# A change to a kernel

A Trainium2 kernel in raw Bass. Each change is traced through the code before it is run; then its result is given, and at the end why.

## The inputs

From the reference program:

~~~python
kernel_name = 'mk_adj_resnorm_d4_adj_r2_f6f165'
~~~

The reference program's inputs, by name, type and shape:

~~~text
x: float32 [4096, 128]
adj: float32 [4096, 4096]
L0_gnn_W1: float32 [128, 128]
L0_gnn_f1: float32 [4096]
L0_gnn_W2: float32 [128, 128]
L0_gnn_f2: float32 [4096]
L1_gnn_beta: float32 [1]
L2_gnn_W_msg: float32 [128, 128]
L2_gnn_b_msg: float32 [128]
L2_gnn_W_ih: float32 [384, 128]
L2_gnn_W_hh: float32 [384, 128]
L2_gnn_b_ih: float32 [384]
L2_gnn_b_hh: float32 [384]
L3_gnn_W_self: float32 [128, 128]
L3_gnn_W_neigh: float32 [128, 128]
~~~

## The kernel

This version passes the check below. Parts that the changes do not touch are left out, as marked.

~~~python
from contextlib import ExitStack
import concourse.bass as bass
from concourse import mybir
ALU = mybir.AluOpType
ACT = mybir.ActivationFunctionType
AX = mybir.AxisListType
F32 = mybir.dt.float32
F32R = mybir.dt.float32r
I32 = mybir.dt.int32
RMAX = bass.bass_isa.ReduceOp.max
D = 128
BANK = 512
BPB = BANK // D
MASK = 1.0e9
COS_EPS = 1e-7
LN_EPS = 1e-5
TINY = 1e-30
PRODUCT_SAFE = 0.7
LOWEST = -3.4028234e38
EARLY = {"f1": None, "f2": None, "W1": D, "W2": D, "ident": D, "bm": 1, "bih": 3, "bhh": 3, "beta": 1}
LATE = {"WmT": D, "WihT": 3 * D, "WhhT": 3 * D, "Ws": D, "Wn": D}
def columns_of(names, NB):
    at, where = 0, {}
    for name, width in names.items():
        where[name] = (at, NB if width is None else width)
        at += where[name][1]
    return where, at
def build(nc, x_rows, adjT, adj, early, late, norms, out):
    N = adj.shape[0]
    NB = N // D
    BK = N // BANK
    HALF = N // 2
    HBK = BK // 2
    TILES = 2 * NB
    RING = 4
    SPLIT_ONCE = (16, NB + 3, NB + 6, NB + 9)
    KEPT = tuple(range(0, TILES, 16))
    CH = 1024
    NCH = N // CH
    NSB = NB // 2
    NBATCH = NB // 2
    LEAD = 4
    SCALE_STEPS = 8
    EARLY_LN = NB - 2 * BPB
    HIGH_BY_DVE = (1, 7, 11, 15)
    X_LOADS = ((0, 1), (1, HBK), (HBK, BK))
    GRU_AT = ((2, 5, 8, 11), (0, 2, 4, 6))
    NORM_AT = ((11, 17), (8, 12))
    HIGH_AT = ((15, 16, 21, 22), (12, 13, 16, 17))
    TURN_AT = (18, 20, 23, 25)
    SELF_AT = (20, 22, 25, 27)
    UNIT_AT, X1_AT = (13, 15, 18, 20), (25, 27)
    X2_LOW_AT = {4: 4, 5: 6, 6: 12, 7: 13}
    X1_BY_ACT, X2_BY_POOL = 2, 6
# ... lines 55 to 57 left out
    def gn(q, t):
        return q * TILES + t
    def is_kept(q, t):
        return q >= 4 and t in KEPT
    def is_split_once(q, t):
        return q < 4 and t in SPLIT_ONCE
# ... lines 64 to 70 left out
    with ExitStack() as ctx:
        def sb(name, shape, dt=F32):
            return ctx.enter_context(nc.sbuf_tensor(name, shape, dt))
        def sb_over(name, shape, dt, base):
            return nc.alloc_sbuf_tensor_at(name, shape, dt, offset=base)
        def next_base():
            return -(-nc.sbuf_base // 32) * 32
        def sem(name):
            return ctx.enter_context(nc.semaphore(name))
# ... lines 80 to 119 left out
        umax = sb("umax", [D, 2])
        flag = sb("flag", [D, 1], I32)
        bsum = sb("bsum", [D, 3])
        ps = ctx.enter_context(nc.psum_tensor("ps", [D, 8, BANK], F32))
        def p(name, a=0, b=None):
            t, (at, w) = (par, early_at[name]) if name in EARLY else (lpar, late_at[name])
            return t[:, at + a:at + (w if b is None else b)]
        def chunk(t, c):
            return t[:, c * BANK:(c + 1) * BANK]
        def block(t, b):
            return t[:, b * D:(b + 1) * D]
        ident = p("ident")
        kept_tile = [kept[:, n // 2, (n % 2) * HALF:(n % 2 + 1) * HALF] for n in range(len(KEPT))]
        rows_of = [row_over_aH, row_over_aL, kept[:, 2, :], kept[:, 3, :]]
# ... lines 134 to 143 left out
        S_BANKS, PT_BANKS, O_BANK, OT_BANK = (0, 2), (4, 5), 6, 7
# ... lines 145 to 148 left out
        BY_ACT = [k for k in range(NBATCH) if k not in HIGH_BY_DVE]
        def a_tiles(q, t):
            if is_split_once(q, t):
                i = SPLIT_ONCE.index(t)
                return onceH[i][:, :], onceL[i][:, :]
            slot = buf_place[q, t] % 2
            return aH[:, slot, :], aL[:, slot, :]
        def a_before(q, t):
            if is_split_once(q, t) or buf_place[q, t] < 2:
                return None
            return buf_tiles[buf_place[q, t] - 2]
        def a_source(q, t):
            if is_kept(q, t):
                return kept_tile[KEPT.index(t)]
            return raw[:, ring_place[q, t] % RING, :]
        def x_done(ln, c):
            by_act = [(1, i) for i in range(X1_BY_ACT)] + [(2, i) for i in range(X2_BY_POOL, BK)] + [(3, i) for i in range(BK)]
            by_pool = [(1, i) for i in range(X1_BY_ACT, BK)] + [(2, i) for i in range(X2_BY_POOL)]
            if (ln, c) in by_act:
                return x_by_act, by_act.index((ln, c)) + 1
            return x_by_pool, by_pool.index((ln, c)) + 1
# ... lines 170 to 184 left out
        t_ready = sem("t_ready")
        dve_step = sem("dve_step")
        rstd_ready = sem("rstd_ready")
        last_by_dve = sem("last_by_dve")
        last_by_act = sem("last_by_act")
        var_ready = sem("var_ready")
        root_ready = sem("root_ready")
        x_by_act = sem("x_by_act")
        x_by_pool = sem("x_by_pool")
        stats_ready = sem("stats_ready")
        unit_by_dve = sem("unit_by_dve")
        unit_by_pool = sem("unit_by_pool")
        unit_by_act = sem("unit_by_act")
        unitT_done = sem("unitT_done")
        unitH_ready = sem("unitH_ready")
        unitL_ready = sem("unitL_ready")
        unormT_done = sem("unormT_done")
        uT_ready = sem("uT_ready")
        u_written = sem("u_written")
        urow_landed = sem("urow_landed")
        umax_ready = sem("umax_ready")
        umax_all = sem("umax_all")
        half_landed = [sem(f"half_landed{i}") for i in range(4)]
        row_landed = [sem(f"row_landed{r}") for r in range(2)]
        deg_done = sem("deg_done")
        bias_ready = sem("bias_ready")
        bw_step = sem("bw_step")
        bw_ready = sem("bw_ready")
        s_ready = sem("s_ready")
        m_ready = sem("m_ready")
        max_ready = sem("max_ready")
        exp_done = sem("exp_done")
        pt_ready = sem("pt_ready")
        ptH_ready = sem("ptH_ready")
        ptH_own = sem("ptH_own")
        ptL_ready = sem("ptL_ready")
        pv_done = sem("pv_done")
        o_copied = sem("o_copied")
        o_turned = sem("o_turned")
        o_step = sem("o_step")
        o_done = sem("o_done")
        xT_done = sem("xT_done")
        xT_ready = sem("xT_ready")
# ... lines 228 to 248 left out
        def wait_bank(eng, q, b):
            h, j = divmod(b, HBK)
            if j == HBK - 1:
                eng.wait_ge(tile_used, q * TILES + (h + 1) * NB)
            else:
                eng.wait_ge(bank_done, (2 * q + h) * (HBK - 1) + j + 1)
        def masks_of_row(sbi, r):
            if sbi == 0:
                return max(n for n, at in enumerate(ORDER0) if at[0] == r) + 1
            return sbi * 2 * NCH + (r + 1) * NCH
        def mask_order(sbi, m):
            return ORDER0[m] if sbi == 0 else divmod(m, NCH)
        @block_ctx.sync
        def _(sp):
            adjT_tiles = adjT.rearrange("(b q) (h c) -> h b q c", q=D, h=2)
            adj_rows = adj.rearrange("(b q) c -> b q c", q=D)
            def load_kept(t):
                sp.dma_start(kept_tile[KEPT.index(t)], adjT_tiles[t // NB, t % NB]).then_inc(kept_landed[KEPT.index(t)], 16)
            def load_tile(q, t):
                s = ring_place[q, t]
                if s >= RING and (q, t) not in first_after_rows:
                    sp.wait_ge(aL_ready, splits_with[ring_tiles[s - RING]])
                sp.dma_start(raw[:, s % RING, :], adjT_tiles[t // NB, t % NB]).then_inc(tile_landed[s % RING], 16)
# ... lines 272 to 299 left out
            sp.wait_ge(urow_landed, 16)
            for sbi in range(1, NSB):
                for r in range(2):
                    sp.wait_ge(m_ready, masks_of_row(sbi - 1, r))
# ... lines 304 to 311 left out
            for n, at in enumerate(of_ring[RING:]):
                load_tile(*at)
                if n == 8:
                    sp.wait_ge(pv_done, NSB * NBATCH)
                    sp.dma_start(lpar[:], late).then_inc(late_landed, 16)
            out_blocks = out.rearrange("(b q) d -> q b d", q=D)
# ... lines 318 to 331 left out
        def _(pool):
            def normalise(ln, c):
                for b in range(c * BPB, (c + 1) * BPB):
                    t = block(xrow, b)
                    ins = pool.tensor_scalar(t, t, mean[:, b:b + 1], rstd[:, b:b + 1], ALU.subtract, ALU.mult)
                ins.then_inc(x_by_pool, 1)
            def low_of_x(split, c):
                pool.wait_ge(yH_ready, split * BK + c + 1)
                pool.wait_ge(yL_ready, split * BK + c)
                pool.tensor_tensor(chunk(yL, c), chunk(xrow, c), chunk(yH, c).bitcast(F32), ALU.subtract).then_inc(yL_ready, 1)
            def stage_unit(sbi, r):
                rb = sbi * 2 + r
                if sbi >= 1:
                    pool.wait_ge(s_ready, masks_of_row(sbi - 1, r))
                if rb > 0:
                    pool.wait_ge(bw_ready, rb)
                c = bass.ts(rb, D)
                pool.tensor_tensor(tmp, unitH[:, c].bitcast(F32), unitL[:, c].bitcast(F32), ALU.add).then_inc(bw_step, 1)
                pool.wait_ge(bw_step, rb * 3 + 1)
                pool.tensor_scalar(tmp, tmp, p("beta"), 0.0, ALU.mult, ALU.add).then_inc(bw_step, 1)
                pool.wait_ge(bw_step, rb * 3 + 2)
                pool.tensor_copy(wH[:, r, :], tmp).then_inc(bw_step, 1)
                pool.wait_ge(bw_step, rb * 3 + 3)
                pool.tensor_tensor(wL[:, r, :], tmp, wH[:, r, :].bitcast(F32), ALU.subtract).then_inc(bw_ready, 1)
            def mask_bias(r, h, nth):
                pool.wait_ge(deg_done, nth)
                t = rowbuf[:, r, h * HALF:(h + 1) * HALF]
                pool.tensor_scalar(t, t, -1.0, MASK, ALU.add, ALU.mult).then_inc(bias_ready, 1)
            pool.wait_ge(unitL_ready, 1)
            for r in range(2):
                stage_unit(0, r)
            pool.wait_ge(unit_by_act, HBK)
            pool.wait_ge(tile_used, 4 * TILES)
            for h in range(2):
                normalise(1, X1_BY_ACT + h)
                for r in range(2 - h):
                    mask_bias(r, h, 2 * h + r + 1)
            pool.wait_ge(umax_ready, 1)
            pool.partition_all_reduce(umax[:, 1:2], umax[:, 0:1], D, RMAX).then_inc(umax_all, 1)
            pool.wait_ge(rstd_ready, 2)
            pool.wait_ge(unitT_done, HBK)
            for i in range(BPB):
                b = (BK - 2) * BPB + i
                ins = pool.tensor_scalar(unit_rows[HBK - 2][:, i * D:(i + 1) * D], block(xrow, b),
                                         mean[:, b:b + 1], s3[:, 1, b:b + 1], ALU.subtract, ALU.mult)
            ins.then_inc(unit_by_pool, 1)
            mask_bias(1, 1, 4)
            pool.wait_ge(unit_by_dve, 2)
            pool.wait_ge(unit_by_pool, 1)
            pool.wait_ge(unit_by_act, HBK + 1)
            for c in range(X1_BY_ACT, BK):
                low_of_x(4, c)
                if c + 2 < BK:
                    normalise(1, c + 2)
            pool.wait_ge(unitL_ready, BK)
            for sbi in range(1, NSB):
                for r in range(2):
                    stage_unit(sbi, r)
                    for h in range(2):
                        mask_bias(r, h, (sbi * 2 + r) * 2 + h + 1)
            pool.wait_ge(rstd_ready, 3)
            for c in range(X2_BY_POOL):
                normalise(2, c)
                if c >= 2:
                    low_of_x(5, c - 2)
        @block_ctx.scalar
        def _(act):
            def split_high(q, t):
                if (q, t) not in splits_with:
                    return
                if not is_kept(q, t):
                    s = ring_place[q, t]
                    act.wait_ge(tile_landed[s % RING], 16 * (s // RING + 1))
                elif q == 4:
                    act.wait_ge(kept_landed[KEPT.index(t)], 16)
                before = a_before(q, t)
                if q == 4 and t < 2:
                    act.wait_ge(pt_ready, (NSB - 1) * NBATCH)
                elif before is not None:
                    act.wait_ge(aH_used, gn(*before) + 1)
                    act.wait_ge(aL_ready, splits_with[before])
                nc.scalar.activation(a_tiles(q, t)[0], a_source(q, t), ACT.Copy).then_inc(aH_ready, 1)
            def high(c, src):
                nc.scalar.activation(chunk(yH, c), src, ACT.Copy).then_inc(yH_ready, 1)
            def turned_sums(q, b, func=ACT.Copy):
                wait_bank(act, q, b)
                if q * BK + b >= HBK:
                    act.wait_ge(proj_done, q * BK + b - HBK + 1)
                nc.scalar.activation(turned[b % HBK], ps[:, b, :], func).then_inc(g_ready, 1)
            def high_of_filtered(q, c):
                act.wait_ge(z_ready, q * BK + c + 1)
                act.wait_ge(tile_used, q * TILES + NB + BPB * (c + 1))
                high(c, filtered[c % HBK])
            def high_of_x(ln, c):
                act.wait_ge(*x_done(ln, c))
                high(c, chunk(xrow, c))
            def normalise(c, done):
                for b in range(c * BPB, (c + 1) * BPB):
                    t = block(xrow, b)
                    ins = nc.scalar.activation(t, t, ACT.Identity, bias=shift[:, b:b + 1], scale=rstd[:, b:b + 1])
                ins.then_inc(done, 1)
            def unit(c):
                for i in range(BPB):
                    b = c * BPB + i
                    ins = nc.scalar.activation(unit_rows[c % HBK][:, i * D:(i + 1) * D], block(xrow, b), ACT.Identity,
                                               bias=ushift[:, b:b + 1], scale=s3[:, 1, b:b + 1])
                ins.then_inc(unit_by_act, 1)
            def root(n, lo, hi):
                w = slice(0, 2) if n < 2 else slice(0, 1)
                act.wait_ge(var_ready, n + 1)
                nc.scalar.activation(s2[:, w, lo:hi], s1[:, w, lo:hi], ACT.Sqrt).then_inc(root_ready, 1)
            def degrees(rb, h):
                sbi, r = divmod(rb, 2)
                if sbi == 0:
                    act.wait_ge(half_landed[2 * h + r], 16)
                elif h == 0:
                    act.wait_ge(row_landed[r], 16 * sbi)
                t = rowbuf[:, r, h * HALF:(h + 1) * HALF]
                nc.scalar.activation(t, t, ACT.Copy, accum_out=degp[:, bass.ds(rb, 1), h]).then_inc(deg_done, 1)
            def exponent(rb, slot, c):
                if c == 0:
                    act.wait_ge(max_ready, rb + 1)
                t = rows_of[slot][:, c * CH:(c + 1) * CH]
                nc.scalar.activation(t, t, ACT.Exp, bias=nmax[:, bass.ds(rb, 1)],
                                     accum_out=psums[:, bass.ds(rb, 1), c]).then_inc(exp_done, 1)
            def unit_high(c):
                act.wait_ge(unitT_done, c + 1)
                nc.scalar.activation(chunk(unitH, c), ps[:, c, :], ACT.Copy).then_inc(unitH_ready, 1)
# ... lines 460 to 478 left out
            for q in (1, 2, 3):
                for t in range(TILES):
# ... lines 481 to 490 left out
                    if q == 3:
                        if u == 11:
                            root(0, 0, NB // 2)
                        for c in range(HBK):
# ... lines 495 to 499 left out
                            if u == UNIT_AT[c] + 3:
                                if c == 0:
                                    act.wait_ge(tile_used, gn(3, SPLIT_ONCE[1]) + 1)
                                unit_high(c)
                        for c in range(X1_BY_ACT):
                            if u == X1_AT[c]:
                                normalise(c, x_by_act)
                            if u == X1_AT[c] + 3:
                                act.wait_ge(tile_used, gn(3, NB + BPB * (c + 1)))
                                high_of_x(1, c)
            for b in range(HBK, BK):
                turned_sums(3, b)
            degrees(0, 0)
            degrees(1, 0)
            degrees(0, 1)
            high_of_x(1, X1_BY_ACT)
            root(1, NB // 2, NB)
            act.wait_ge(unitT_done, HBK)
            act.wait_ge(rstd_ready, 2)
            unit(BK - 1)
            act.wait_ge(unormT_done, 1)
            nc.scalar.activation(uT, ps[0:NB, OT_BANK, 0:D], ACT.Copy).then_inc(uT_ready, 1)
            for c in range(HBK, BK):
                unit_high(c)
            degrees(1, 1)
            high_of_x(1, X1_BY_ACT + 1)
            def turned_high(sbi, k):
                n = sbi * NBATCH + k
                act.wait_ge(pt_ready, n + 1)
                if n >= 2:
                    act.wait_ge(pv_done, n - 1)
                nc.scalar.activation(ptH[:, k % 2, :], ps[:, PT_BANKS[k % 2], :], ACT.Copy).then_inc(ptH_ready, 1)
            def o_copy(sbi):
                act.wait_ge(pv_done, sbi * NBATCH + NBATCH)
                nc.scalar.activation(oT[:], ps[:, O_BANK, 0:2 * D], ACT.Copy).then_inc(o_copied, 1)
            def high_after_sums(c):
                act.wait_ge(pv_done, (NSB - 1) * NBATCH + 2 * c + 2)
                high_of_x(2, c)
            def super_block(sbi, parity, more, before):
                nxt = sbi + 1
                first_r0, first_r1 = 2 * NCH + 1 - LEAD, 4 * NCH + 1 - LEAD
                for k in range(NBATCH):
                    if k == 0 and before:
                        o_copy(sbi - 1)
                    if k not in HIGH_BY_DVE:
                        turned_high(sbi, k)
                    if k + NBATCH - first_r1 < NCH and before:
                        exponent(sbi * 2 + 1, 2 * parity + 1, k + NBATCH - first_r1)
                    if first_r0 <= k < first_r0 + NCH and more >= 1:
                        exponent(nxt * 2, 2 * (1 - parity), k - first_r0)
                    if k >= first_r1 and more >= 1:
                        exponent(nxt * 2 + 1, 2 * (1 - parity) + 1, k - first_r1)
                    if k in (1, 3) and more >= 1:
                        degrees(nxt * 2 + 1, k // 2)
                    if k in (9, 11) and more == 2:
                        degrees((nxt + 1) * 2, (k - 9) // 2)
                    if more == 1 and k == 2:
                        root(2, 0, EARLY_LN)
                    if more == 0 and k in (8, 10):
                        split_high(4, (k - 8) // 2)
                    if more == 0 and k >= 5 and k % 2 == 1:
                        high_after_sums((k - 5) // 2)
            for r in range(2):
                for c in range(NCH):
                    exponent(r, r, c)
                    if r == 0:
                        high_of_x(1, HBK + c)
                    if r == 1 and c >= 2:
                        degrees(2, c - 2)
            super_block(0, 0, 2, False)
            for sbi in range(1, NSB - 2):
                super_block(sbi, sbi % 2, 2, True)
            super_block(NSB - 2, 0, 1, True)
            super_block(NSB - 1, 1, 0, True)
            o_copy(NSB - 1)
            def x_turned(n, c):
                act.wait_ge(xT_done, n + 1)
                nc.scalar.activation(chunk(xT, c), ps[:, x_bank[n], :], ACT.Copy).then_inc(xT_ready, 1)
            def sums_out(c):
                wait_bank(act, 4, c)
                act.wait_ge(yL_ready, 5 * BK + c + 1)
                nc.scalar.activation(chunk(xrow, c), ps[:, c, :], ACT.Copy).then_inc(g_ready, 1)
            def message(c):
                act.wait_ge(msg_done, c + 1)
                if c >= 2:
                    act.wait_ge(in_done, c - 1)
                nc.scalar.activation(msg_s[c % 2], ps[:, gru_bank[c], :], ACT.Relu, bias=p("bm")).then_inc(msg_ready, 1)
            def gates(c):
# ... lines 588 to 603 left out
            def high_of_state(c):
                act.wait_ge(tile_used, 4 * TILES + NB + BPB * (c + 1))
                high_of_x(3, c)
            def gru_steps(h, u):
                if u in (1, 2):
# ... lines 609 to 616 left out
                for g in range(2):
                    if u == NORM_AT[h][g]:
                        root(4 + 2 * h + g, (h * HBK + 2 * g) * BPB, (h * HBK + 2 * g + 2) * BPB)
                    if u in (NORM_AT[h][g] + 2, NORM_AT[h][g] + 3):
                        c = h * HBK + 2 * g + u - NORM_AT[h][g] - 2
                        act.wait_ge(rstd_ready, 5 + 2 * h + g)
                        normalise(c, x_by_act)
                for i in range(HBK):
                    c = h * HBK + i
# ... lines 626 to 629 left out
            for t in range(2, TILES):
# ... lines 631 to 633 left out
                if t in (8, 10):
                    act.wait_ge(rstd_ready, 4)
                    normalise(X2_BY_POOL + (t - 8) // 2, x_by_act)
                if t in (11, 12):
                    high_after_sums(X2_BY_POOL + t - 11)
# ... lines 639 to 667 left out
        def _(dve):
            chain = [0]
            chunks_counted = [0]
            def count(ins):
                chain[0] += 1
                ins.then_inc(dve_step, 1)
            def link(ins):
                count(ins)
                dve.wait_ge(dve_step, chain[0])
            def split_low(q, t):
                if (q, t) not in splits_with:
                    return
                high, low = a_tiles(q, t)
                before = a_before(q, t)
                if q == 4 and t < 2:
                    dve.wait_ge(pt_ready, (NSB - 1) * NBATCH)
                elif before is not None:
                    dve.wait_ge(tile_used, gn(*before) + 1)
                dve.wait_ge(aH_ready, splits_with[q, t])
                dve.tensor_tensor(low, a_source(q, t), high.bitcast(F32), ALU.subtract).then_inc(aL_ready, 1)
            def low(split, c, src):
                dve.wait_ge(yH_ready, split * BK + c + 1)
                if c > 0:
                    dve.wait_ge(yL_ready, split * BK + c)
                dve.tensor_tensor(chunk(yL, c), src, chunk(yH, c).bitcast(F32), ALU.subtract).then_inc(yL_ready, 1)
            def filtered_rows(q, b):
                dve.wait_ge(proj_done, q * BK + b + 1)
                n = q * BK + b
                if n >= HBK:
                    dve.wait_ge(yL_ready, BK + n - HBK + 1)
                if q == 1:
                    dve.tensor_copy(filtered[b % HBK], ps[:, b, :]).then_inc(z_ready, 1)
                else:
                    filt = p("f1" if q == 0 else "f2", b * BPB, (b + 1) * BPB)
                    dve.tensor_tensor(filtered[b % HBK].rearrange("p (b d) -> p b d", d=D),
                                      ps[:, b, :].rearrange("p (b d) -> p b d", d=D),
                                      filt.unsqueeze(2).to_broadcast([D, BPB, D]), ALU.mult).then_inc(z_ready, 1)
            def bank_stats(c, value):
                dve.wait_ge(t_ready, value)
                for b in range(c * BPB, (c + 1) * BPB):
                    ins = dve.bn_stats(stats[:, b:b + 1, :], block(xrow, b))
                ins.then_inc(stats_ready, 1)
            def scale_step(i, nroot, value, lo, hi):
# ... lines 711 to 728 left out
                elif i == 2 and norms_too:
                    n2 = s1[:, 1, lo:hi]
                    link(dve.scalar_tensor_tensor(out=n2, in0=d, scalar=float(D), in1=raw_m2, op0=ALU.mult, op1=ALU.add))
                    dve.tensor_scalar(n2, n2, TINY, None, ALU.max)
                    dve.tensor_tensor(v, v, d, ALU.add).then_inc(var_ready, 1)
                elif i == 2:
# ... lines 735 to 741 left out
                elif i == 6:
                    count(dve.tensor_scalar(r, q, 0.5, None, ALU.mult))
                elif i == 7 and norms_too:
                    link(dve.reciprocal(q, r))
                    link(dve.tensor_tensor(unorm[:, lo:hi], s2[:, 0, lo:hi], s3[:, 1, lo:hi], ALU.mult))
                    dve.tensor_scalar(epsu[:, lo:hi], unorm[:, lo:hi], COS_EPS, None, ALU.mult)
                    dve.tensor_copy(rstd[:, lo:hi], s3[:, 0, lo:hi])
                    for to, by in ((shift, 0), (ushift, 1)):
# ... lines 750 to 752 left out
                elif i == 7:
                    link(dve.reciprocal(rstd[:, lo:hi], r))
                    dve.scalar_tensor_tensor(out=shift[:, lo:hi], in0=mean[:, lo:hi], scalar=-1.0, in1=rstd[:, lo:hi],
                                             op0=ALU.mult, op1=ALU.mult).then_inc(rstd_ready, 1)
            def turned_rows(c, q_done):
                dve.wait_ge(proj_done, q_done)
                dve.tensor_tensor(chunk(xrow, c), ps[:, c, :], chunk(xrow, c), ALU.add).then_inc(t_ready, 1)
            def unit_low(c):
                dve.wait_ge(unitH_ready, c + 1)
                dve.tensor_tensor(chunk(unitL, c), ps[:, c, :], chunk(unitH, c).bitcast(F32), ALU.subtract).then_inc(unitL_ready, 1)
            for q in range(4):
                for t in range(TILES):
# ... lines 765 to 780 left out
                    if q == 3:
# ... lines 782 to 791 left out
                        for c in range(HBK):
                            if u == UNIT_AT[c] + 4:
                                unit_low(c)
                        for c in range(X1_BY_ACT):
                            if u == X1_AT[c] + 4:
                                low(4, c, chunk(xrow, c))
            for c in range(HBK, BK):
                turned_rows(c, 3 * BK + c + 1)
                if c > HBK:
                    bank_stats(c - 1, c)
            bank_stats(BK - 1, BK)
            for i in range(SCALE_STEPS):
                scale_step(i, 1, BK, NB // 2, NB)
            dve.tensor_reduce(umax[:, 0:1], unorm[:], AX.X, ALU.max).then_inc(umax_ready, 1)
            dve.wait_ge(rstd_ready, 2)
            dve.wait_ge(unitT_done, HBK)
            for c in (HBK, HBK + 1):
                for i in range(BPB):
                    b = c * BPB + i
                    ins = dve.tensor_scalar(unit_rows[c % HBK][:, i * D:(i + 1) * D], block(xrow, b),
                                            mean[:, b:b + 1], s3[:, 1, b:b + 1], ALU.subtract, ALU.mult)
                ins.then_inc(unit_by_dve, 1)
            dve.wait_ge(umax_all, 1)
            link(dve.tensor_scalar(flag[:], umax[:, 1:2], PRODUCT_SAFE, None, ALU.is_gt))
            small_norms = dve.value_load(flag[0:1, 0:1], min_val=0, max_val=1)
            def mask_chunk(sbi, m):
                r, c = mask_order(sbi, m)
                rb, n = sbi * 2 + r, sbi * 2 * NCH + m
                row = rows_of[2 * (sbi % 2) + r]
                with dve.If(small_norms > 0):
                    dve.wait_ge(s_ready, n + 1)
                    dve.wait_ge(urow_landed, 16)
                    corr = row[:, c * CH:(c + 1) * CH]
                    dve.tensor_scalar(corr, xT[:, c * CH:(c + 1) * CH], epsu[:, rb:rb + 1], 1.0, ALU.mult, ALU.add)
                    dve.drain()
                    dve.reciprocal(corr, corr)
                    dve.drain()
                    dve.tensor_tensor(S2[m % 2], S2[m % 2], corr, ALU.mult)
                    dve.drain()
                dve.wait_ge(s_ready, n + 1)
                if sbi == 0 and m % 2 == 0:
                    dve.wait_ge(bias_ready, m // 2 + 1)
                elif c in (0, NCH // 2):
                    dve.wait_ge(bias_ready, rb * 2 + c // (NCH // 2) + 1)
                dve.tensor_tensor_reduce(row[:, c * CH:(c + 1) * CH], S2[m % 2], rowbuf[:, r, c * CH:(c + 1) * CH],
                                         1.0, LOWEST, ALU.add, ALU.max, cmax[:, r, c:c + 1]).then_inc(m_ready, 1)
                if c == NCH - 1:
                    dve.wait_ge(m_ready, n + 1)
                    dve.tensor_reduce(nmax[:, rb:rb + 1], cmax[:, r, :], AX.X, ALU.max, negate=True).then_inc(max_ready, 1)
            def turned_low(sbi, k):
                if k in HIGH_BY_DVE:
                    own = HIGH_BY_DVE.index(k)
                    dve.wait_ge(pt_ready, sbi * NBATCH + k + 1)
                    if sbi * NBATCH + k >= 2:
                        dve.wait_ge(pv_done, sbi * NBATCH + (k - 1))
                    dve.tensor_copy(ptH[:, k % 2, :], ps[:, PT_BANKS[k % 2], :]).then_inc(ptH_own, 1)
                    dve.wait_ge(ptH_own, sbi * len(HIGH_BY_DVE) + (own + 1))
                else:
                    dve.wait_ge(ptH_ready, sbi * len(BY_ACT) + (BY_ACT.index(k) + 1))
                dve.tensor_tensor(ptL[:, k % 2, :], ps[:, PT_BANKS[k % 2], :], ptH[:, k % 2, :].bitcast(F32),
                                  ALU.subtract).then_inc(ptL_ready, 1)
            def o_rows(sbi):
                rows = bass.ds(sbi * 2, 2)
                dve.wait_ge(o_turned, sbi + 1)
                dve.tensor_reduce(rsum[:], psums[:, rows, :], AX.X, ALU.add).then_inc(o_step, 1)
                dve.wait_ge(o_step, sbi * 2 + 1)
                dve.reciprocal(rsum[:], rsum[:]).then_inc(o_step, 1)
                dve.wait_ge(o_step, sbi * 2 + 2)
                for r in range(2):
                    b = sbi * 2 + r
                    t = xrow[:, bass.ts(b, D)]
                    ins = dve.scalar_tensor_tensor(out=t, in0=ps[:, OT_BANK, r * D:(r + 1) * D], scalar=rsum[:, r:r + 1],
                                                   in1=t, op0=ALU.mult, op1=ALU.add)
                ins.then_inc(o_done, 1)
            def o_stats(sbi):
                dve.wait_ge(o_done, sbi + 1)
                for r in range(2):
                    b = sbi * 2 + r
                    dve.bn_stats(stats[:, bass.ds(b, 1), :], xrow[:, bass.ts(b, D)]).then_inc(stats_ready, 1)
            def super_block(sbi, more, before):
                for k in range(NBATCH):
                    m = (k + LEAD - 2) // 2
                    if k % 2 == 0 and m < 2 * NCH and more >= 1:
                        mask_chunk(sbi + 1, m)
                    if k % 2 == 0 and m >= 2 * NCH and more == 2:
                        mask_chunk(sbi + 2, m - 2 * NCH)
                    turned_low(sbi, k)
                    if k == 5 and before:
                        o_rows(sbi - 1)
                    if k == 9 and before:
                        o_stats(sbi - 1)
                    if more == 1 and k == 0:
                        for i in range(3):
                            scale_step(i, 2, BK + EARLY_LN, 0, EARLY_LN)
                    if more == 1 and k == 4:
                        for i in range(3, SCALE_STEPS):
                            scale_step(i, 2, BK + EARLY_LN, 0, EARLY_LN)
                    if more == 0 and k in (9, 12):
                        split_low(4, (k - 9) // 3)
# ... lines 891 to 895 left out
            super_block(0, 2, False)
            for sbi in range(1, NSB - 2):
                super_block(sbi, 2, True)
            super_block(NSB - 2, 1, True)
            super_block(NSB - 1, 0, True)
            def gru_argument(c):
                narg = chunk(xrow, c)
                dve.wait_ge(r_ready, c + 1)
                dve.wait_ge(hn_done, c + 1)
                dve.scalar_tensor_tensor(out=narg, in0=ps[:, gru_bank[c] + 3, :], scalar=p("bhh", 2, 3), in1=r_s[c % 2],
                                         op0=ALU.add, op1=ALU.mult).then_inc(hn_used, 1)
                dve.wait_ge(hn_used, c + 1)
                dve.wait_ge(in_done, c + 1)
                dve.tensor_tensor(narg, narg, ps[:, gru_bank[c], :], ALU.add).then_inc(narg_ready, 1)
            def gru_mix(c):
                ng, zg = n_s[c % 2], z_s[c % 2]
                dve.wait_ge(zg_ready, c + 1)
                dve.scalar_tensor_tensor(out=zg, in0=zg, scalar=1.0, in1=chunk(xT, c), op0=ALU.add,
                                         op1=ALU.mult).then_inc(carried_ready, 1)
                dve.wait_ge(rest_ready, c + 1)
                dve.wait_ge(n_ready, c + 1)
                dve.tensor_tensor(ng, ng, rest_s[c % 2], ALU.mult).then_inc(mix_step, 1)
                dve.wait_ge(mix_step, c + 1)
                dve.wait_ge(carried_ready, c + 1)
                dve.tensor_tensor(ng, ng, zg, ALU.add).then_inc(gru_ready, 1)
            def gru_rows(c):
                dve.wait_ge(gruT_done, c + 1)
                dve.wait_ge(n_ready, c + 1)
                dve.tensor_copy(chunk(xrow, c), ps[:, gru_bank[c] + 3, :]).then_inc(t_ready, 1)
            def residual(c):
                dve.wait_ge(self_done, c + 1)
                dve.wait_ge(yL_ready, 6 * BK + c + 1)
                t = chunk(xrow, c)
                dve.tensor_tensor(t, t, ps[:, self_bank[c], :], ALU.add).then_inc(sum_ready, 1)
# ... lines 930 to 974 left out
            def last_rows(c):
                dve.wait_ge(proj_done, 4 * BK + c + 1)
                dve.wait_ge(sum_ready, c + 1)
                for i in range(BPB):
                    b = c * BPB + i
                    t = block(xrow, b)
                    ins = dve.scalar_tensor_tensor(out=t, in0=ps[:, c, i * D:(i + 1) * D], scalar=rdeg[:, b:b + 1], in1=t,
                                                   op0=ALU.mult, op1=ALU.add)
                ins.then_inc(t_ready, 1)
# ... lines 984 to 1013 left out
        def _(pe):
# ... lines 1015 to 1038 left out
            def banks_free(q, h):
                if q < 4:
                    pe.wait_ge(z_ready, (q - 1) * BK + (h + 1) * HBK)
                elif q == 4 and h == 0:
                    pe.wait_ge(m_ready, NB * NCH)
                elif q == 4:
                    pe.wait_ge(xT_ready, BK)
                    pe.wait_ge(o_done, NSB)
                else:
                    pe.wait_ge(sum_ready, (h + 1) * HBK)
                    pe.wait_ge(t_ready, BK + (h + 1) * HBK)
            def project(q, b, weights):
                pe.wait_ge(g_ready, q * BK + b + 1)
                for i in range(BPB):
                    o, t = ps[:, b, i * D:(i + 1) * D], turned[b % HBK][:, i * D:(i + 1) * D]
                    if weights is None:
                        ins = pe.transpose(o, t, ident)
                    else:
                        ins = pe.matmul(o, t, weights, start=True, stop=True)
                ins.then_inc(proj_done, 1)
            def unit_turn(c):
                for i in range(BPB):
                    ins = pe.transpose(ps[:, c, i * D:(i + 1) * D], unit_rows[c % HBK][:, i * D:(i + 1) * D], ident)
                ins.then_inc(unitT_done, 1)
# ... lines 1063 to 1079 left out
            def scores(sbi, q):
                m, j = divmod(q, CH // BANK)
                r, c = mask_order(sbi, m)
                if j == 0:
                    if c == 0:
                        pe.wait_ge(bw_ready, sbi * 2 + (r + 1))
                    if sbi * 2 * NCH + m >= 2:
                        pe.wait_ge(m_ready, sbi * (2 * NCH) + (m - 1))
                if sbi == 0:
                    pe.wait_ge(unitL_ready, c * (CH // BANK) + j + 1)
                o = ps[:, S_BANKS[m % 2] + j, :]
                col = slice(c * CH + j * BANK, c * CH + (j + 1) * BANK)
                pe.matmul(o, wH[:, r, :], unitH[:, col], start=True, stop=False)
                pe.matmul(o, wH[:, r, :], unitL[:, col], start=False, stop=False)
                ins = pe.matmul(o, wL[:, r, :], unitH[:, col], start=False, stop=True)
                if j == CH // BANK - 1:
                    ins.then_inc(s_ready, 1)
            def turn_batch(sbi, k, first):
                n = sbi * NBATCH + k
                if k % (NBATCH // NCH) == 0:
                    pe.wait_ge(exp_done, sbi * (2 * NCH) + (NCH + k // (NBATCH // NCH) + 1))
                if not first:
                    pe.wait_ge(ptL_ready, n - 1)
                for a in range(2):
                    for r in range(2):
                        j = 2 * k + a
                        ins = pe.transpose(ps[:, PT_BANKS[k % 2], (2 * a + r) * D:(2 * a + r + 1) * D],
                                           rows_of[2 * (sbi % 2) + r][:, j * D:(j + 1) * D], ident)
                ins.then_inc(pt_ready, 1)
            def sum_batch(sbi, k, before):
                n = sbi * NBATCH + k
                if k == 0 and before:
                    pe.wait_ge(o_copied, sbi)
                pe.wait_ge(ptL_ready, n + 1)
                if not before and k % 2 == 0:
                    pe.wait_ge(yL_ready, 4 * BK + k // 2 + 1)
                o = ps[:, O_BANK, 0:2 * D]
                for a in range(2):
                    j = 2 * k + a
# ... lines 1119 to 1123 left out
            def turn_sums(sbi, first):
                pe.wait_ge(o_copied, sbi + 1)
                if first:
                    pe.wait_ge(uT_ready, 1)
                else:
                    pe.wait_ge(o_done, sbi)
                for r in range(2):
                    ins = pe.transpose(ps[:, OT_BANK, r * D:(r + 1) * D], oT[:, r * D:(r + 1) * D], ident)
                ins.then_inc(o_turned, 1)
            def super_block(sbi, more, before, second=False):
                for k in range(NBATCH):
                    turn_batch(sbi, k, not before and k < 2)
                    if k < NBATCH - LEAD and more >= 1:
                        scores(sbi + 1, k + LEAD)
                    if k >= NBATCH - LEAD and more == 2:
                        scores(sbi + 2, k - NBATCH + LEAD)
                    if k >= 1:
                        sum_batch(sbi, k - 1, before)
                    if k == 2 and before:
                        turn_sums(sbi - 1, second)
                sum_batch(sbi, NBATCH - 1, before)
            for q in range(HBK):
                project(3, HBK + q, None)
                scores(0, q)
            pe.wait_ge(umax_ready, 1)
            pe.wait_ge(t_ready, BK)
            pe.transpose(ps[0:NB, OT_BANK, 0:D], unorm[:], ident).then_inc(unormT_done, 1)
            pe.wait_ge(unit_by_dve, 1)
            unit_turn(HBK)
            pe.wait_ge(unit_by_dve, 2)
            unit_turn(HBK + 1)
            pe.wait_ge(unit_by_pool, 1)
            unit_turn(HBK + 2)
            pe.wait_ge(unit_by_act, HBK + 1)
            pe.wait_ge(uT_ready, 1)
            unit_turn(HBK + 3)
            for q in range(HBK, NBATCH):
                scores(0, q)
            for q in range(LEAD):
                scores(1, q)
            super_block(0, 2, False)
            super_block(1, 2, True, True)
            for sbi in range(2, NSB - 2):
                super_block(sbi, 2, True)
            super_block(NSB - 2, 1, True)
            super_block(NSB - 1, 0, True)
            def turn_chunk(n, c):
                pe.wait_ge(*x_done(n // BK + 2, c))
                if n >= 2:
                    pe.wait_ge(xT_ready, n - 1)
                if n >= BK:
                    pe.wait_ge(narg_ready, (c // HBK + 1) * HBK)
                    pe.wait_ge(r_ready, (c // HBK + 1) * HBK)
                for i in range(BPB):
                    ins = pe.transpose(ps[:, x_bank[n], i * D:(i + 1) * D], block(xrow, c * BPB + i), ident)
                ins.then_inc(xT_done, 1)
            def message(c):
                pe.wait_ge(g_ready, 4 * BK + c + 1)
                if c >= 1:
                    pe.wait_ge(narg_ready, c)
                pe.matmul(ps[:, gru_bank[c], :], p("WmT"), chunk(xrow, c), start=True, stop=True).then_inc(msg_done, 1)
            def gate(bank, wi, wh, c):
                pe.matmul(ps[:, bank, :], p("WhhT")[:, wh], chunk(xT, c), start=True, stop=False)
                return pe.matmul(ps[:, bank, :], p("WihT")[:, wi], msg_s[c % 2], start=False, stop=True)
            R, Z, NG = (slice(i * D, (i + 1) * D) for i in range(3))
# ... lines 1189 to 1202 left out
            def gru_turn(c):
                pe.wait_ge(gru_ready, c + 1)
                pe.wait_ge(hn_used, c + 1)
                for i in range(BPB):
                    ins = pe.transpose(ps[:, gru_bank[c] + 3, i * D:(i + 1) * D], n_s[c % 2][:, i * D:(i + 1) * D], ident)
                ins.then_inc(gruT_done, 1)
            def own_share(c):
                pe.wait_ge(xT_ready, BK + c + 1)
                pe.wait_ge(zg_ready, (c // HBK + 1) * HBK)
                pe.wait_ge(t_ready, BK + (c // HBK + 1) * HBK)
                if c % HBK >= 2:
                    pe.wait_ge(sum_ready, c - 1)
                for i in range(BPB):
                    ins = pe.matmul(ps[:, self_bank[c], i * D:(i + 1) * D], chunk(xT, c)[:, i * D:(i + 1) * D], p("Ws"), start=True, stop=True)
                ins.then_inc(self_done, 1)
# ... lines 1218 to 1232 left out
            def last_share(b):
                pe.wait_ge(g_ready, 5 * BK + b + 1)
                for i in range(BPB):
                    ins = pe.matmul(ps[:, b, i * D:(i + 1) * D], gathered[b % HBK][:, i * D:(i + 1) * D], p("Wn"), start=True, stop=True)
                ins.then_inc(proj_done, 1)
            for t in range(TILES):
                tile(4, t)
                if t == 1:
                    turn_sums(NSB - 1, False)
                if 6 <= t < 6 + 2 * BK and t % 2 == 0:
                    turn_chunk((t - 6) // 2, (t - 6) // 2)
# ... lines 1244 to 1256 left out
NAMES = ("x_rows", "adjT", "adj", "early", "late")
def kernel(x, adj, L0_gnn_W1, L0_gnn_f1, L0_gnn_W2, L0_gnn_f2, L1_gnn_beta, L2_gnn_W_msg, L2_gnn_b_msg, L2_gnn_W_ih,
# ... lines 1259 to 1263 left out
    N = x.shape[0]
    NB = N // D
    def columns(v, n):
        return np.asarray(v).reshape(n, D).T
# ... lines 1268 to 1279 left out
    args = [nc.dram_tensor(n, arrays[n].shape, F32, kind="ExternalInput").ap() for n in NAMES]
    out = nc.dram_tensor("out", (N, D), F32, kind="ExternalOutput").ap()
    norms = nc.dram_tensor("norms", (N // D, D), F32, kind="Internal").ap()
# ... lines 1283 to 1286 left out
~~~

## The check

Each version is built for the chip and then run in the instruction-level simulator with its race detector on. The run must end, and the outputs must be finite and agree with the reference within bounds. A version can fail by a data race, a semaphore race, a deadlock, NaN or inf, wrong values, a read of memory that it has not written, or a refusal by the build. The simulator fills memory that was never written with NaN and refuses most reads of bytes that still belong to an earlier tile.

## Change 1, to the kernel above

~~~diff
--- before.py
+++ after.py
@@ -203,6 +203,7 @@
         u_written = sem("u_written")
         urow_landed = sem("urow_landed")
         umax_ready = sem("umax_ready")
+        umaxT_done = sem("umaxT_done")
         umax_all = sem("umax_all")
         half_landed = [sem(f"half_landed{i}") for i in range(4)]
         row_landed = [sem(f"row_landed{r}") for r in range(2)]
@@ -362,12 +363,10 @@
                 stage_unit(0, r)
             pool.wait_ge(unit_by_act, HBK)
             pool.wait_ge(tile_used, 4 * TILES)
-            for h in range(2):
-                normalise(1, X1_BY_ACT + h)
-                for r in range(2 - h):
-                    mask_bias(r, h, 2 * h + r + 1)
-            pool.wait_ge(umax_ready, 1)
-            pool.partition_all_reduce(umax[:, 1:2], umax[:, 0:1], D, RMAX).then_inc(umax_all, 1)
+            normalise(1, X1_BY_ACT)
+            mask_bias(0, 0, 1)
+            mask_bias(1, 0, 2)
+            normalise(1, X1_BY_ACT + 1)
             pool.wait_ge(rstd_ready, 2)
             pool.wait_ge(unitT_done, HBK)
             for i in range(BPB):
@@ -375,16 +374,28 @@
                 ins = pool.tensor_scalar(unit_rows[HBK - 2][:, i * D:(i + 1) * D], block(xrow, b),
                                          mean[:, b:b + 1], s3[:, 1, b:b + 1], ALU.subtract, ALU.mult)
             ins.then_inc(unit_by_pool, 1)
+            mask_bias(0, 1, 3)
             mask_bias(1, 1, 4)
             pool.wait_ge(unit_by_dve, 2)
             pool.wait_ge(unit_by_pool, 1)
             pool.wait_ge(unit_by_act, HBK + 1)
-            for c in range(X1_BY_ACT, BK):
+            normalise(1, HBK)
+            low_of_x(4, X1_BY_ACT)
+            pool.wait_ge(unitL_ready, BK)
+            stage_unit(1, 0)
+            normalise(1, HBK + 1)
+            low_of_x(4, X1_BY_ACT + 1)
+            stage_unit(1, 1)
+            for h in range(2):
+                mask_bias(0, h, 5 + h)
+            normalise(1, HBK + 2)
+            normalise(1, HBK + 3)
+            for c in range(HBK, BK):
                 low_of_x(4, c)
-                if c + 2 < BK:
-                    normalise(1, c + 2)
-            pool.wait_ge(unitL_ready, BK)
-            for sbi in range(1, NSB):
+                if c == HBK + 1:
+                    for h in range(2):
+                        mask_bias(1, h, 7 + h)
+            for sbi in range(2, NSB):
                 for r in range(2):
                     stage_unit(sbi, r)
                     for h in range(2):
@@ -553,6 +564,8 @@
                         degrees(nxt * 2 + 1, k // 2)
                     if k in (9, 11) and more == 2:
                         degrees((nxt + 1) * 2, (k - 9) // 2)
+                    if not before and k < 2 * HBK and k % 2 == 1:
+                        high_of_x(1, HBK + k // 2)
                     if more == 1 and k == 2:
                         root(2, 0, EARLY_LN)
                     if more == 0 and k in (8, 10):
@@ -562,8 +575,6 @@
             for r in range(2):
                 for c in range(NCH):
                     exponent(r, r, c)
-                    if r == 0:
-                        high_of_x(1, HBK + c)
                     if r == 1 and c >= 2:
                         degrees(2, c - 2)
             super_block(0, 0, 2, False)
@@ -811,8 +822,10 @@
                     ins = dve.tensor_scalar(unit_rows[c % HBK][:, i * D:(i + 1) * D], block(xrow, b),
                                             mean[:, b:b + 1], s3[:, 1, b:b + 1], ALU.subtract, ALU.mult)
                 ins.then_inc(unit_by_dve, 1)
+            dve.wait_ge(umaxT_done, 1)
+            dve.tensor_reduce(umax[0:1, 1:2], ps[0:1, O_BANK, 0:D], AX.X, ALU.max).then_inc(umax_all, 1)
             dve.wait_ge(umax_all, 1)
-            link(dve.tensor_scalar(flag[:], umax[:, 1:2], PRODUCT_SAFE, None, ALU.is_gt))
+            link(dve.tensor_scalar(flag[0:1, :], umax[0:1, 1:2], PRODUCT_SAFE, None, ALU.is_gt))
             small_norms = dve.value_load(flag[0:1, 0:1], min_val=0, max_val=1)
             def mask_chunk(sbi, m):
                 r, c = mask_order(sbi, m)
@@ -1147,12 +1160,14 @@
                 scores(0, q)
             pe.wait_ge(umax_ready, 1)
             pe.wait_ge(t_ready, BK)
+            pe.transpose(ps[0:1, O_BANK, 0:D], umax[:, 0:1], ident).then_inc(umaxT_done, 1)
             pe.transpose(ps[0:NB, OT_BANK, 0:D], unorm[:], ident).then_inc(unormT_done, 1)
             pe.wait_ge(unit_by_dve, 1)
             unit_turn(HBK)
             pe.wait_ge(unit_by_dve, 2)
             unit_turn(HBK + 1)
             pe.wait_ge(unit_by_pool, 1)
+            pe.wait_ge(umax_all, 1)
             unit_turn(HBK + 2)
             pe.wait_ge(unit_by_act, HBK + 1)
             pe.wait_ge(uT_ready, 1)
~~~

### Trace

1. Hunks.
 - A new semaphore `umaxT_done`.
 - Pool, early part: the loop is unrolled, `mask_bias(0, 1, 3)` moves later, and the wait on `umax_ready` goes with the `partition_all_reduce`.
 - Pool, middle: `normalise(1, 4..7)`, `low_of_x(4, 2..7)`, `stage_unit(1, r)` and the four mask biases of super-block 1 are re-ordered. The general loop starts at 2.
 - ACT: `high_of_x(1, 4..7)` moves from the first exponents into `super_block(0)`, at k = 1, 3, 5, 7.
 - DVE: a `tensor_reduce` of `ps[0:1, O_BANK, 0:D]` into `umax[0:1, 1:2]`, and `flag` shrinks to partition 0.
 - PE: a transpose of `umax[:, 0:1]` into bank 6, and a wait on `umax_all` before `unit_turn(HBK + 2)`.

2. Sizes. Four entries in `UNIT_AT` go with `HBK` = 4. So BK = 8, N = 4096, NB = 32, TILES = 64, NCH = 4, NSB = 16, NBATCH = 16. One more semaphore joins the list.

3. Is the new transpose legal? Its input is [128, 1], its output [1, 128] fp32 in PSUM, its identity [128, 128]. It has the form of the neighbouring `pe.transpose(ps[0:NB, OT_BANK, 0:D], unorm[:], ident)`. The output is 512 bytes of one bank, starting at partition 0. The Trainium skill's TensorE page gives `out = in.T @ identity`, which yields a row of the 128 per-partition maxima. Legal.

4. Is bank 6 free at that point? It last held `project(3, 6, None)`, read by `turned_rows(6, ...)`. The transpose comes after `pe.wait_ge(t_ready, BK)`, so all eight `turned_rows` are complete. The scores issued so far use banks 0 to 3. The next writer of bank 6 is `unit_turn(6)`, now behind `pe.wait_ge(umax_all, 1)`, which fires when the DVE read completes. Meanwhile PE writes banks 7, 4 and 5, and ACT reads 7 and then 4 and 5. Nothing else touches bank 6 in that window.

5. Does that handshake cycle? DVE raises `umax_ready`, waits `rstd_ready` 2 and `unitT_done` 4, writes units 4 and 5, then waits `umaxT_done`. PE needs only `umax_ready` and `t_ready` 8 for the transpose, and `unit_by_dve` 1 and 2 for turns 4 and 5. DVE then reduces and raises `umax_all`, and PE does turn 6. Each wait points backward.

6. `flag`. The reduce writes `umax[0:1, 1:2]`. `dve.wait_ge(umax_all, 1)` orders the same-engine read, and `link` waits before `value_load(flag[0:1, 0:1])`. Only partition 0 is read and partition 0 is written. The reduce takes one PSUM input on VectorE and writes SBUF. `umax_all` has one incrementer in the printed code, now DVE. The maximum over 128 per-partition maxima is the same global value.

7. Which waits left the Pool? Only `umax_ready`. The unit of chunk 6 reads `mean` and `s3` behind `rstd_ready` 2. `normalise(1, 4)` reads `rstd` after `unit_by_dve` 2 as well, raised by DVE after its scale steps. `normalise(1, 4..7)` overwrites `xrow` chunks whose raw values the units read. All four follow `unit_by_dve` 2, `unit_by_pool` 1 and `unit_by_act` 5, so no unit still reads them.

8. Mask-bias order. Before: (0,0), (1,0), (0,1), (1,1), with deg counts 1 to 4. After: the same order and counts. ACT runs `degrees(0,0)`, `(1,0)`, `(0,1)`, `(1,1)`, which matches. For super-block 1 the old formula `(sbi * 2 + r) * 2 + h + 1` gives 5, 6 and 7, 8; the new literals `5 + h` and `7 + h` agree.

9. `x_done` counts. The Pool's list is (1,2)..(1,7), then (2,0), (2,1). The new order of normalise calls is 2, 3, 4, 5, 6, 7, so each count still means its chunk. `yH_ready` on ACT: chunks 0 to 3, then 4 to 7 in `super_block(0)`, before any split-5 increment. `yL_ready`: low 2, 3, 4..7 ascending, each waiting on the previous count.

10. Can the Pool stall before super-block 0? `low_of_x(4, 2)` needs yH 35, from `high_of_x(1, 2)`, which needs only `normalise(1, 2)`. `unitL_ready` 8 needs turns 4 to 7, `unit_high` on ACT, and DVE work in left-out lines. Mask chunks of super-block 0 need at most bias 4, already issued. `stage_unit(1, 0)` and `(1, 1)` wait at most for `s_ready` 8. Scores of m = 7 wait `m_ready` 6, served by biases 1 to 3. `low_of_x(4, 3)` between them needs yH 36, from ACT after `degrees(1, 1)`. ORDER0 is left out, but its counts are unchanged.

11. `mask_bias(0, h, 5 + h)` needs `deg_done` 5 and 6, from `degrees(2, c - 2)` beside `exponent(1, 2)` and `(1, 3)`. These need `max_ready` 2, so masks 0 to 7. DVE does those before `mask_chunk(1, 0)`, which needs bias 5. No circle.

12. Now the risky stretch. The Pool's `low_of_x(4, 4)` needs yH 37 from ACT at k = 1, and `low_of_x(4, 5)` needs yH 38 at k = 3. Only then do biases 7 and 8 come. Who needs bias 7? DVE at k = 6, m = 4, order (1, 0), rb = 3: 3*2+0+1 = 7. Does ACT reach k = 3 without DVE k = 6? `turned_high(0, 3)` needs `pt_ready` 4 and `pv_done` 2. PE's turn 3 needs `ptL_ready` 2, DVE k = 1. `sum_batch(0, 1)` at PE k = 2 needs `ptL_ready` 2. Scores at PE k = 2 (q = 6, m = 3) need `m_ready` 10, which is `mask_chunk(1, 1)` at DVE k = 0. All are earlier. `degrees(3, 0)` and `(3, 1)` stand before the highs in the same k, so deg 7 and 8 exist.

13. Middle and end. ACT k = 5 runs `exponent(2, ...)` first and needs `max_ready` 3, from `mask_chunk(1, 3)` at DVE k = 4; that needs `s_ready` 12, scores q = 7 at PE k = 3. Then high 6; high 7 comes at k = 7. PE consumers: `sum_batch(0, 8)` at k = 9 needs yL 37, and `sum_batch(0, 14)` at k = 15 needs yL 40. Both come after ACT k = 7. The Pool then does `stage_unit(2, 0)`, needing `s_ready` 12, for scores at PE k = 12. `mask_bias` of super-block 2, row 0, needs deg 9 and 10 from ACT k = 9 and 11; DVE wants bias 9 at k = 14. No cycle here either.

14. Later `xrow` writes. `o_rows(sbi)` adds into blocks 2*sbi and 2*sbi+1. Chunk 4 is blocks 16 to 19, first touched by `o_rows(8)`, long after PE passed yL 40, which implies low 7 and high 7. Chunks 2 and 3 were normalised early and read before the same yL chain. `stage_unit` still waits `bw_ready` for `tmp`, and `s_ready` for wH and wL.

15. Weighing. No fault was found. The riskiest access is the DVE read of bank 6 against `unit_turn(6)`, closed by `pe.wait_ge(umax_all, 1)`. The riskiest ordering is biases 7 and 8 behind `low_of_x(4, 5)`, closed by ACT reaching k = 3 on waits that DVE serves by k = 1. What stays open is left-out lines such as `sum_batch`, the ring loads and the aliasing of `tmp`. The forecast is a pass.

Verdict before the run: it passes the check (chance of passing: 85 in 100).

### Result

The version passed the check. It also gave the right result on a Trainium2 chip.

## Why change 1 passed

A near version failed with a data race:

~~~text
PsumBankConflict: PSUM bank conflict (core 0): DVE READ(ps) and the earlier PE WRITE(ps) both use PSUM bank 7, partitions 0-31, and nothing orders them: the earlier instruction is PE instruction #3230 and engine DVE is only synchronized with PE instructions through #3229.
Prior Instruction I-12840 :  PE Matmult out=[dt.float32@ps_set+3584:[[4096, 32], [1, 128]]] in=[dt.float32@par_set+320:[[456, 128], [1, 128]], dt.float32@unorm_set:[[32, 128], [1, 32]]] start_tensor_calc=True stop_tensor_calc=True is_transpose=True tile_size=(128, 32) tile_position=(0, 0)  update:S[unormT_done]++1
[cut]
~~~

From that version to this one:

~~~diff
--- before.py
+++ after.py
@@ -824,5 +824,5 @@
                 ins.then_inc(unit_by_dve, 1)
             dve.wait_ge(umaxT_done, 1)
-            dve.tensor_reduce(umax[0:1, 1:2], ps[0:1, OT_BANK, D:2 * D], AX.X, ALU.max).then_inc(umax_all, 1)
+            dve.tensor_reduce(umax[0:1, 1:2], ps[0:1, O_BANK, 0:D], AX.X, ALU.max).then_inc(umax_all, 1)
             dve.wait_ge(umax_all, 1)
             link(dve.tensor_scalar(flag[0:1, :], umax[0:1, 1:2], PRODUCT_SAFE, None, ALU.is_gt))
@@ -1161,5 +1161,5 @@
             pe.wait_ge(umax_ready, 1)
             pe.wait_ge(t_ready, BK)
-            pe.transpose(ps[0:1, OT_BANK, D:2 * D], umax[:, 0:1], ident).then_inc(umaxT_done, 1)
+            pe.transpose(ps[0:1, O_BANK, 0:D], umax[:, 0:1], ident).then_inc(umaxT_done, 1)
             pe.transpose(ps[0:NB, OT_BANK, 0:D], unorm[:], ident).then_inc(unormT_done, 1)
             pe.wait_ge(unit_by_dve, 1)
@@ -1168,8 +1168,8 @@
             unit_turn(HBK + 1)
             pe.wait_ge(unit_by_pool, 1)
+            pe.wait_ge(umax_all, 1)
             unit_turn(HBK + 2)
             pe.wait_ge(unit_by_act, HBK + 1)
             pe.wait_ge(uT_ready, 1)
-            pe.wait_ge(umax_all, 1)
             unit_turn(HBK + 3)
             for q in range(HBK, NBATCH):
~~~

The riskiest place is VectorE's new read of the transposed maxima while TensorE goes on to its next transposes. The Trainium skill's PSUM page gives the rule: two engines in one bank and one 32-partition quadrant collide even at disjoint columns, so the access must be ordered per bank.

Here the row sits in `ps[0:1, O_BANK, 0:D]`, bank 6. After `umaxT_done`, TensorE writes bank 7 (`unorm[:]`), then banks 4 and 5. The next write of bank 6 is `unit_turn(HBK + 2)`, behind `pe.wait_ge(umax_all, 1)`, and `umax_all` is raised by the reduce that reads the row. Earlier use of bank 6 is finished by `pe.wait_ge(t_ready, BK)`.

The near version put the row in `OT_BANK`, columns `D:2 * D`. The transpose of `unorm[:]` into columns `0:D` of the same bank follows at once. The message names that write (I-12840, `unormT_done`, PE #3230) and says DVE is synchronized only through #3229, likely the transpose of `umax`. The DVE read it names is likely the new reduce. Its `umax_all` wait stood before `unit_turn(HBK + 3)`, which guarded the later bank 7 write but not this one.

The re-ordered Pool work also holds: biases 7 and 8 need ACT only as far as k = 3, while DVE first asks for bias 7 at k = 6.

The trace in hindsight. Step 4 decided it: it listed TensorE's writes after the new transpose (banks 7, 4, 5) and found the bank 6 write behind `umax_all`. Steps 12 and 13 closed the deadlock risk, and their counts recompute: yH 37 and 38, `m_ready` 10, `s_ready` 12, bias 7 at k = 6.

Step 9 is false where it ends the Pool's list with "(2, 0), (2, 1)". `X2_BY_POOL` is 6, so the list runs from (2,0) to (2,5). The entries for layer norm 1 come first, so its conclusion stands.

Step 15 left `sum_batch`, the ring loads and the aliasing of `tmp` open. The run found no fault there in the simulator, and the chip gave the right result.

To carry over. When a small result is parked in a PSUM bank for another engine to read, list the producer's next writes by bank and quadrant, not by columns, and check that each one into that bank and quadrant is ordered before or after the read, as here after it by a wait on the read's own semaphore.
